# A change to a kernel

A Trainium2 kernel in raw Bass. Each change is traced through the code before it is run; then its result is given, and at the end why.

## The inputs

From the reference program:

~~~python
kernel_name = 'mk_lm_tower_d1_tok_ids256_r4_cce5fc'
~~~

The reference program's inputs, by name, type and shape:

~~~text
x: int32 [128, 128]
L0_tok_emb_table: float32 [129, 64]
L0_tok_W_in: float32 [64, 64]
L0_tok_b_oah: float32 [64]
L0_attn_w_qkv: float32 [768, 64]
L0_attn_w_out: float32 [64, 256]
L0_attn_b_out: float32 [64]
L0_ffn_gamma: float32 [64]
L0_ffn_beta: float32 [64]
L0_ffn_Wr: float32 [64, 8]
L0_ffn_br: float32 [8]
L0_ffn_W1: float32 [8, 64, 128]
L0_ffn_b1: float32 [8, 128]
L0_ffn_W2: float32 [8, 128, 64]
L0_ffn_b2: float32 [8, 64]
~~~

## The kernel

This version passes the check below. Parts that the changes do not touch are left out, as marked.

~~~python
from contextlib import ExitStack
import concourse.bass as bass
from concourse import mybir
F32 = mybir.dt.float32
F32R = mybir.dt.float32r
BF16 = mybir.dt.bfloat16
I32 = mybir.dt.int32
ALU = mybir.AluOpType
ACT = mybir.ActivationFunctionType
AX = mybir.AxisListType
B, T, C = 128, 128, 64
HEADS, DH = 4, 64
E, H = 8, 128
GB = 4
NG = B // GB
GT = GB * T
VROWS = T + 1
ROW = 3 * C // 2 + C
SCALE = DH ** -0.5
EPS_LN = 1e-5
EPS_NRM = 1e-12
BIG = 3.0e38
def live(unit, count=NG):
    return not isinstance(unit, int) or 0 <= unit < count
def ge(eng, sem, value):
    if not isinstance(value, int) or value > 0:
        eng.wait_ge(sem, value)
def build_program(nc, x, emb_ext, w_in_t, b_oah, w_qkv, w_out_t, b_out, gamma, beta, w_r, b_r,
                  w1, b1_t, w2, b2, out):
    with ExitStack() as ctx:
        def sb(name, shape, dt=F32):
            return ctx.enter_context(nc.sbuf_tensor(name, shape, dt))
        def ps(name):
            return ctx.enter_context(nc.psum_tensor(name, [128, 512], F32))
        def sem(name):
            return ctx.enter_context(nc.semaphore(name))
        def ring(name, shape, dt=F32, n=2):
            return [sb(f"{name}{i}", shape, dt) for i in range(n)]
        ident = sb("ident", [128, 128])
# ... lines 40 to 42 left out
        minus_half = sb("minus_half", [128, GB])
# ... lines 44 to 46 left out
        maskT = sb("maskT", [T, B])
        start_f = sb("start_f", [1, B])
        start_i = sb("start_i", [1, B], I32)
        emb_f = sb("emb_f", [128, 2, C])
        emb_rest = sb("emb_rest", [128, 2, C])
        emb_tab = sb("emb_tab", [128, 2, ROW])
        emb0 = sb("emb0", [1, C])
        emb0_sq = sb("emb0_sq", [1, C])
        nrm0 = sb("nrm0", [C, B])
        w_in_sb = sb("w_in_sb", [C, C])
        b_oah_bc = sb("b_oah_bc", [128, C])
        b_out_bc = sb("b_out_bc", [128, C])
        qkv = sb("qkv", [DH, 3 * HEADS, 2, C])
        wo = sb("wo", [DH, HEADS, C])
        m_hi = sb("m_hi", [128, HEADS * C], F32R)
        m_lo = sb("m_lo", [128, HEADS * C], F32R)
# ... lines 63 to 65 left out
        w1_hi = sb("w1_hi", [128, E, H], F32R)
        w1_lo = sb("w1_lo", [128, E, H], F32R)
        b1_sb = sb("b1_sb", [H, E])
        w2_sb = sb("w2_sb", [H, E, C])
        b2_diag = sb("b2_diag", [GB * E, GB * C])
        wr_f = sb("wr_f", [128, E])
        wr_split = sb("wr_split", [128, 2, E], F32R)
        br_bc = sb("br_bc", [128, E])
        gamma2 = sb("gamma2", [128, 1])
        beta2 = sb("beta2", [128, 1])
        descend = sb("descend", [128, GB, E])
        resid = sb("resid", [T, B, C])
        ids = ring("ids", [128, GT], I32)
        pe_rows = ring("pe_rows", [T, GB, ROW])
        rel = ring("rel", [T, GB, T], BF16)
        n2 = ring("n2", [C, GB])
        n2g = ring("n2g", [C, GB])
        rn = ring("rn", [C, GB])
        p1s = ring("p1s", [C, GT])
        cnt = ring("cnt", [T, GB])
        rcnt = ring("rcnt", [T, GB])
        h0 = ring("h0", [T, GB, C])
        hcur = ring("hcur", [T, GB, C])
        hsum = ring("hsum", [T, GB])
        nmean = ring("nmean", [T, GB])
# ... lines 91 to 95 left out
        xn = ring("xn", [T, GB, 2, C])
# ... lines 97 to 108 left out
        xs2 = ring("xs2", [128, GT], F32R)
# ... lines 110 to 128 left out
        hT = ring("hT", [H, E, GT])
# ... lines 130 to 133 left out
        table = nc.dram_tensor("table", (256, ROW), F32, kind="Internal").ap()
        S = [ps("psS0"), ps("psS1")]
        PT = [ps("psT0"), ps("psT1")]
        O = [ps("psO0"), ps("psO1")]
        M = [ps("psM0"), ps("psM1")]
        s_ld_x, s_ld_emb, s_ld_att, s_ld_ffn = (sem(n) for n in ("ld_x", "ld_emb", "ld_att", "ld_ffn"))
        s_const, s_zero, s_one = sem("const"), sem("zero"), sem("one")
        s_causal = sem("causal_done")
        s_xflt, s_xT, s_keyT, s_len, s_start, s_startf = (sem(n) for n in ("xflt", "xTd", "keyT", "len", "start", "startf"))
        s_emb, s_table, s_e0, s_n0, s_nrm0 = (sem(n) for n in ("emb", "tabled", "e0", "n0", "nrm0d"))
        s_fold, s_split, s_w1 = sem("fold"), sem("split"), sem("w1split")
        s_b2z = sem("b2z")
        s_ids = [sem("ids_a"), sem("ids_b")]
        s_rows = [sem("rows_a"), sem("rows_b")]
        (s_rel, pe_n2, s_n2, s_n2g, s_rn, pe_p1, s_p1s, pe_o1, s_cnt, s_rcnt, s_h0, s_h, s_hsum, s_nmean,
         s_xc, s_sq, s_vsum, s_var, s_rstd, s_xn, s_base_h) = (
            sem(f"a_{n}") for n in ("rel", "pe_n2", "n2", "n2g", "rn", "pe_p1", "p1s", "pe_o1", "cnt", "rcnt", "h0",
                                    "h", "hsum", "nmean", "xc", "sq", "vsum", "var", "rstd", "xn", "base_h"))
# ... lines 152 to 155 left out
        (b_hsum, b_nmean, b_xc, b_sq, b_vsum, b_var, b_rstd, b_xn, bpe_d, b_xT, b_xhi, b_xs) = (
            sem(f"b_{n}") for n in ("hsum", "nmean", "xc", "sq", "vsum", "var", "rstd", "xn", "pe_d", "xT", "xhi", "xs"))
        (bpe_lg, b_lg, b_top, b_eq, b_rank, b_best, b_hot1, b_rest, b_top2, b_eq2, b_rank2, b_best2, b_hot2,
         b_gap, b_th, b_wfirst, b_hdif, b_hmul, b_w, bpe_wT, b_wT, bpe_yb, b_base) = (
            sem(f"b_{n}") for n in ("pe_lg", "lg", "top", "eq", "rank", "best", "hot1", "rest", "top2", "eq2", "rank2",
                                    "best2", "hot2", "gap", "th", "wfirst", "hdif", "hmul", "w", "pe_wT", "wT",
                                    "pe_yb", "base"))
        (bpe_l1, b_gelu, bpe_y, b_prod, b_moe, b_final) = (
            sem(f"b_{n}") for n in ("pe_l1", "gelu", "pe_y", "prod", "moe", "out"))
        s_heads2 = sem("a_heads2")
        b_whalf, b_lg_part = sem("b_whalf"), sem("b_lg_part")
        s_store = [sem("store_a"), sem("store_b")]
        block = ctx.enter_context(nc.Block())
        ids_flat = x.rearrange("b t -> (b t)")
        LOOP_A = (4, 30)
        STEPS_A = NG + 2
        LOOP_B = (4, 32)
        HALVES = (0, 64)
        FFN_LOADED = 16 * (11 + GB)
        STEPS_B = NG + 3
        def sweep(eng, step, loop, steps):
            for k in range(loop[0]):
                step(k, k % 2)
            with eng.Fori(loop[0] // 2, loop[1] // 2) as i:
                step(2 * i, 0)
                step(2 * i + 1, 1)
            for k in range(loop[1], steps):
                step(k, k % 2)
        @block.sync
        def _(sp):
            sp.dma_start(x_int[:], x).then_inc(s_ld_x, 16)
            sp.dma_start(emb_f[:], emb_ext.rearrange("(c p) n -> p c n", p=128)).then_inc(s_ld_emb, 16)
            sp.dma_start(emb0[:], emb_ext[T:T + 1, :]).then_inc(s_ld_emb, 16)
            for d in range(2):
                sp.dma_start(qkv[:, :, d, :], w_qkv.rearrange("(c e) d -> e c d", e=DH)).then_inc(s_ld_att, 16)
            sp.dma_start(wo[:], w_out_t.rearrange("(h e) o -> e h o", e=DH)).then_inc(s_ld_att, 16)
            sp.dma_start(w_in_sb[:], w_in_t).then_inc(s_ld_att, 16)
            sp.dma_start(b_oah_bc[:], b_oah.partition_broadcast(128)).then_inc(s_ld_att, 16)
            sp.dma_start(b_out_bc[:], b_out.partition_broadcast(128)).then_inc(s_ld_att, 16)
            sp.wait_ge(s_emb, 1)
            sp.dma_start(table.rearrange("(c p) n -> p c n", p=128), emb_tab[:]).then_inc(s_table, 16)
            sp.wait_ge(s_table, 16)
            sp.wait_ge(s_start, 1)
            def step(k, par):
                ge(sp, s_rel, k - 1)
                sp.dma_start(ids[par][:], ids_flat[bass.ds(k * GT, GT)].partition_broadcast(128)) \
                  .then_inc(s_ids[par], 16)
                ge(sp, pe_p1, k - 1)
                for b in range(GB):
                    first = sp.value_load(start_i[0:1, bass.ds(k * GB + b, 1)], min_val=0, max_val=T)
                    sp.dma_start(pe_rows[par][:, b, :], table[bass.ds(first, T), :]).then_inc(s_rows[par], 16)
            sweep(sp, step, (2, NG), NG)
            def store(k, par):
                ge(sp, b_final, k + 1)
                sp.dma_start(out[bass.ds(k * GB, GB)].rearrange("b t c -> t b c"), yout[par][:]) \
                  .then_inc(s_store[par], 16)
            sweep(sp, store, (2, NG), NG)
            for par in range(2):
                sp.wait_ge(s_store[par], 16 * NG // 2)
        @block.gpsimd
        def _(pool):
# ... lines 217 to 222 left out
            pool.affine_select(out=causal[:], in_=causal[:], compare_op=ALU.is_ge, fill=0.0, base=0,
                               pattern=[[-1, T]], channel_multiplier=1).then_inc(s_causal, 1)
            pool.memset(b2_diag[:], 0.0).then_inc(s_b2z, 1)
            pool.dma_start(w1_f[0:C], w1.rearrange("e d h -> d e h")).then_inc(s_ld_ffn, 16)
            pool.dma_start(w1_f[C:128], w1.rearrange("e d h -> d e h")).then_inc(s_ld_ffn, 16)
            pool.dma_start(b1_sb[:], b1_t).then_inc(s_ld_ffn, 16)
            pool.dma_start(w2_sb[:], w2.rearrange("e h c -> h e c")).then_inc(s_ld_ffn, 16)
            pool.dma_start(br_bc[:], b_r.partition_broadcast(128)).then_inc(s_ld_ffn, 16)
            for d in range(2):
                pool.dma_start(wr_f[d * C:d * C + C], w_r).then_inc(s_ld_ffn, 16)
                pool.dma_start(gamma2[d * C:d * C + C], gamma.unsqueeze(1)).then_inc(s_ld_ffn, 16)
                pool.dma_start(beta2[d * C:d * C + C], beta.unsqueeze(1)).then_inc(s_ld_ffn, 16)
            pool.wait_ge(s_b2z, 1)
            for b in range(GB):
                pool.dma_start(b2_diag[b * E:b * E + E, b * C:b * C + C], b2).then_inc(s_ld_ffn, 16)
            pool.wait_ge(s_split, 1)
            pool.wait_ge(s_ld_att, 96)
            def add_pair(m_attn, col, par):
                ge(pool, s_on, 2 * m_attn + 2)
                ge(pool, s_attn, m_attn - 1)
                pool.tensor_tensor(heads2[par][:], onorm[par][:, :, 0:2, :], onorm[par][:, :, 2:4, :], ALU.add) \
                    .then_inc(s_heads2, 1)
                pool.wait_ge(s_heads2, m_attn + 1)
                ge(pool, s_h1, m_attn - 1)
                pool.tensor_tensor(attn[par][:], heads2[par][:, :, 0, :], heads2[par][:, :, 1, :], ALU.add) \
                    .then_inc(s_attn, 1)
                pool.wait_ge(s_attn, m_attn + 1)
                dst = resid[:, bass.ds(col, 2), :]
                pool.tensor_tensor(dst, dst, attn[par][:], ALU.add).then_inc(s_h1, 1)
            def step(k, par):
                a = k - 2
                if live(k):
                    ge(pool, s_p1s, k - 1)
                    pool.wait_ge(s_n2g, k + 1)
                    pool.tensor_tensor(rn[par][:], n2g[par][:], minus_half[0:C, :], ALU.pow).then_inc(s_rn, 1)
                if live(a - 1):
                    ge(pool, s_base_h, a)
                    add_pair(2 * (a - 1), (a - 1) * GB, 0)
                if live(k):
                    pool.wait_ge(s_h0, k + 1)
                    ge(pool, s_hsum, k - 1)
                    ge(pool, s_base_h, k - 1)
                    pool.tensor_tensor(hcur[par][:], h0[par][:], b_oah_bc[:].unsqueeze(1).broadcast_to([T, GB, C]),
                                       ALU.add).then_inc(s_h, 1)
                    pool.wait_ge(s_h, k + 1)
                    pool.tensor_tensor(resid[:, bass.ds(k * GB, GB), :], hcur[par][:],
                                       b_out_bc[:].unsqueeze(1).broadcast_to([T, GB, C]), ALU.add).then_inc(s_base_h, 1)
                    pool.wait_ge(s_nmean, k + 1)
                    ge(pool, s_xn, k - 1)
                    pool.tensor_tensor(xc[par][:], hcur[par][:], nmean[par][:].unsqueeze(2).broadcast_to([T, GB, C]),
                                       ALU.add).then_inc(s_xc, 1)
                    ge(pool, s_vsum, k - 1)
                    pool.wait_ge(s_xc, k + 1)
                    pool.tensor_tensor(sq[par][:], xc[par][:], xc[par][:], ALU.mult).then_inc(s_sq, 1)
                if live(a - 1):
                    add_pair(2 * (a - 1) + 1, (a - 1) * GB + 2, 1)
                if live(k):
                    pool.wait_ge(s_var, k + 1)
                    pool.tensor_tensor(rstd[par][:], var[par][:], minus_half[:], ALU.pow).then_inc(s_rstd, 1)
            sweep(pool, step, LOOP_A, STEPS_A + 1)
            def expert_step(k, par):
                opp = 1 - par
                if live(k):
                    pool.wait_ge(b_nmean, k + 1)
                    ge(pool, b_xn, k - 1)
                    pool.tensor_tensor(xc[par][:], resid[:, bass.ds(k * GB, GB), :],
                                       nmean[par][:].unsqueeze(2).broadcast_to([T, GB, C]), ALU.add).then_inc(b_xc, 1)
                    ge(pool, b_vsum, k - 1)
                    pool.wait_ge(b_xc, k + 1)
                    pool.tensor_tensor(sq[par][:], xc[par][:], xc[par][:], ALU.mult).then_inc(b_sq, 1)
                if live(k - 2):
                    g = k - 2
                    pool.wait_ge(b_th, g + 1)
                    pool.tensor_tensor(whalf[par][:], th[par][:], half[:], ALU.mult).then_inc(b_whalf, 1)
                    pool.wait_ge(b_whalf, g + 1)
                    ge(pool, b_hmul, g - 1)
                    pool.tensor_tensor(wfirst[par][:], whalf[par][:], half[:], ALU.add).then_inc(b_wfirst, 1)
                    pool.wait_ge(b_hot2, g + 1)
                    pool.tensor_tensor(hdif[par][:], hot1[par][:], hot2[par][:], ALU.subtract).then_inc(b_hdif, 1)
                    pool.wait_ge(b_hdif, g + 1)
                    pool.wait_ge(b_wfirst, g + 1)
                    pool.tensor_tensor(hmul[par][:], hdif[par][:],
                                       wfirst[par][:].unsqueeze(2).broadcast_to([T, GB, E]), ALU.mult).then_inc(b_hmul, 1)
                    ge(pool, b_prod, 4 * (g - 1))
                    ge(pool, bpe_wT, g - 1)
                    pool.wait_ge(b_hmul, g + 1)
                    pool.tensor_tensor(wfull[par][:], hmul[par][:], hot2[par][:], ALU.add).then_inc(b_w, 1)
                if live(k):
                    pool.wait_ge(b_var, k + 1)
                    pool.tensor_tensor(rstd[par][:], var[par][:], minus_half[:], ALU.pow).then_inc(b_rstd, 1)
                if live(k - 3):
                    g = k - 3
                    pool.wait_ge(b_moe, 4 * (g + 1))
                    pool.wait_ge(b_base, g + 1)
                    ge(pool, s_store[opp], 8 * (g - opp))
                    pool.tensor_tensor(yout[opp][:], moe[opp][:], base[opp][:], ALU.add).then_inc(b_final, 1)
            pool.wait_ge(s_xn, NG)
            sweep(pool, expert_step, LOOP_B, STEPS_B)
        @block.tensor
        def _(pe):
            pe.wait_ge(s_const, 1)
            pe.wait_ge(s_xflt, 1)
            pe.transpose(M[0][:, 0:B], x_flt[:], ident[:]).then_inc(s_xT, 1)
            pe.wait_ge(s_keyT, 2)
            pe.matmul(M[1][0:1, 0:B], ones_col[:], maskT[:], start=True, stop=True).then_inc(s_len, 1)
            pe.wait_ge(s_startf, 1)
            pe.wait_ge(s_e0, 1)
            pe.matmul(O[0][0:C, 0:B], emb0_sq[:], start_f[:], start=True, stop=True).then_inc(s_n0, 1)
            pe.wait_ge(s_ld_att, 96)
            for h in range(HEADS):
                pe.matmul(S[0][:, h * C:h * C + C], qkv[:, h, :, :], qkv[:, HEADS + h, 0, :], start=True, stop=True)
            for h in range(HEADS):
                last = pe.matmul(S[1][:, h * C:h * C + C], qkv[:, 2 * HEADS + h, :, :], wo[:, h, :],
                                 start=True, stop=True)
            last.then_inc(s_fold, 1)
            pe.wait_ge(s_split, 1)
            pe.wait_ge(s_nrm0, 1)
            pe.wait_ge(s_keyT, 3)
            def dots(s, b, par, a):
                q = b % 2
                if b == 0:
                    ge(pe, s_z, a + 1)
                ge(pe, s_exp, s - 1)
                for p in range(2):
                    last = pe.matmul(S[q][:, 2 * p * T:2 * p * T + 2 * T], z[p][par][:, b * T:b * T + T],
                                     xdiag[par][:, b, :, :], start=True, stop=True)
                last.then_inc(pe_dots, 1)
            def turn(s, q):
                ge(pe, s_exp, s + 1)
                ge(pe, s_pt, s - 1)
                for h in range(HEADS):
                    last = pe.transpose(PT[q][:, h * T:h * T + T], prob[q][:, h, :], ident[:])
                last.then_inc(pe_t, 1)
            def weigh(s, b, par, g):
                q = b % 2
                if b == 0:
                    ge(pe, s_u01, g + 1)
                    ge(pe, s_u23, g + 1)
                ge(pe, s_pt, s + 1)
                ge(pe, s_on, s - 1)
                for h in range(HEADS):
                    for t in HALVES:
                        last = pe.matmul(O[q][t:t + 64, h * (C + 1):(h + 1) * (C + 1)], probT[q][:, h, t:t + 64],
                                         u[par][:, b, h, :], start=True, stop=True)
                last.then_inc(pe_v, 1)
            def step(k, par):
                a, opp = k - 2, 1 - par
                if live(a):
                    dots(4 * a, 0, par, a)
                if live(k):
                    rows = pe_rows[par][:].bitcast(BF16)
                    pe.wait_ge(s_rows[par], 32 * (k - par) + 64)
                    ge(pe, s_u01, k - 1)
                    for b in range(GB):
                        last = pe.matmul(M[1][0:C, b:b + 1], pe_rows[par][:, b, 3 * C // 2:ROW],
                                         maskT[:, bass.ds(k * GB + b, 1)], start=True, stop=True)
                    last.then_inc(pe_n2, 1)
                    pe.wait_ge(s_rel, k + 1)
                    ge(pe, s_u23, k - 1)
                    ge(pe, s_h0, k)
                    for b in range(GB):
                        for part in range(3):
                            last = pe.matmul(M[0][0:C, b * T:b * T + T], rows[:, b, part * C:part * C + C],
                                             rel[par][:, b, :], start=(part == 0), stop=(part == 2))
                    last.then_inc(pe_p1, 1)
                if live(a - 1):
                    turn(4 * a - 1, 1)
                    weigh(4 * a - 2, 2, opp, a - 1)
                if live(k - 1):
                    pe.wait_ge(s_xn, k)
                    ge(pe, s_n2, k + 1 if live(k) else 0)
                    for b in range(GB):
                        last = pe.transpose(M[1][:, b * T:b * T + T], xn[opp][:, b, :, :], ident[:])
                    last.then_inc(pe_d, 1)
                if live(a):
                    dots(4 * a + 1, 1, par, a)
                if live(a):
                    turn(4 * a, 0)
                if live(k):
                    pe.wait_ge(s_p1s, k + 1)
                    for b in range(GB):
                        pe.matmul(M[0][:, GB * C + b:GB * C + b + 1], rel[par][:, b, :], ones_bf[:], start=True, stop=True)
                    for b in range(GB):
                        for t in HALVES:
                            last = pe.matmul(M[0][t:t + 64, b * C:b * C + C], p1s[par][:, b * T + t:b * T + t + 64],
                                             w_in_sb[:], start=True, stop=True)
                    last.then_inc(pe_o1, 1)
                if live(a - 1):
                    weigh(4 * a - 1, 3, opp, a - 1)
                if live(a):
                    dots(4 * a + 2, 2, par, a)
                    turn(4 * a + 1, 1)
# ... lines 415 to 428 left out
                if live(k - 1):
                    pe.wait_ge(s_z, k)
                    for half, done in ((0, pe_u01), (1, pe_u23)):
                        bank = M[1 - half]
                        for b in range(2):
# ... lines 434 to 436 left out
                            last = pe.matmul(dst, xs[opp][:, tok:tok + T], n_lo[:], start=False, stop=True)
                        last.then_inc(done, 1)
                if live(a):
                    weigh(4 * a + 1, 1, par, a)
# ... lines 441 to 445 left out
            pe.wait_ge(s_u23, NG)
            pe.wait_ge(s_ld_ffn, FFN_LOADED)
            pe.wait_ge(s_w1, 2)
            L, Y, Dp, Lg, Wb = S, O, PT[0], PT[1], M[0]
            def expert_step(k, par):
                opp = 1 - par
                for e in range(E):
                    if live(k - 2):
                        g, n = k - 2, 8 * (k - 2) + e
                        if e == 0:
                            pe.wait_ge(b_xs, g + 1)
                        ge(pe, b_gelu, n - 1)
                        pe.matmul(L[e % 2][:], w1_hi[:, e, :], xs2[par][:], start=True, stop=False)
                        pe.matmul(L[e % 2][:], w1_lo[:, e, :], xs2[par][:], start=False, stop=True).then_inc(bpe_l1, 1)
                    if e == 1 and live(k - 1):
                        pe.wait_ge(b_xn, k)
                        ge(pe, b_xT, k - 1)
                        for b in range(GB):
                            last = pe.transpose(Dp[:, b * T:b * T + T], xn[opp][:, b, :, :], ident[:])
                        last.then_inc(bpe_d, 1)
                    if e == 5 and live(k - 1):
                        pe.wait_ge(b_xs, k)
                        ge(pe, b_lg, k - 1)
                        for b in range(GB):
                            last = pe.matmul(Lg[:, b * 2 * E:(b + 1) * 2 * E], xs2[opp][:, b * T:b * T + T], wr_split[:],
                                             start=True, stop=True)
                        last.then_inc(bpe_lg, 1)
                    if e == 5 and live(k - 2):
                        pe.wait_ge(b_w, k - 1)
                        ge(pe, b_base, k - 2)
                        pe.transpose(Wb[0:GB * E, 256:256 + T], wfull[par][:], ident[:]).then_inc(bpe_wT, 1)
                    if e == 7 and live(k - 2):
                        pe.wait_ge(b_wT, k - 1)
                        pe.matmul(Wb[:, 0:GB * C], wT[par][:], b2_diag[:], start=True, stop=True).then_inc(bpe_yb, 1)
                    if live(k - 3):
                        g, b = k - 3, e // 2
                        if e == 0:
                            pe.wait_ge(b_gelu, 8 * (g + 1))
                        if e % 2 == 0:
                            ge(pe, b_prod, 4 * g + b - 1)
                        for i in range(4 * (e % 2), 4 * (e % 2) + 4):
                            for t in HALVES:
                                last = pe.matmul(Y[b % 2][t:t + 64, i * C:i * C + C],
                                                 hT[opp][:, i, b * T + t:b * T + t + 64], w2_sb[:, i, :],
                                                 start=True, stop=True)
                        if e % 2:
                            last.then_inc(bpe_y, 1)
            sweep(pe, expert_step, LOOP_B, STEPS_B)
        @block.scalar
        def _(act):
            def exps(s, q):
                ge(act, s_nmax, s + 1)
                ge(act, pe_t, s - 1)
                for h in range(HEADS):
                    last = act.activation(prob[q][:, h, :], S[q][:, h * T:h * T + T], ACT.Exp, bias=nmax[q][:, h:h + 1])
                last.then_inc(s_exp, 1)
            def take_turned(s, q):
                ge(act, pe_t, s + 1)
                ge(act, pe_v, s - 1)
                act.copy(probT[q][:], PT[q][:].rearrange("p (h i) -> p h i", h=HEADS)).then_inc(s_pt, 1)
            act.wait_ge(s_split, 1)
            def step(k, par):
                a, opp = k - 2, 1 - par
                if live(a):
                    exps(4 * a, 0)
                if live(a - 1):
                    take_turned(4 * a - 1, 1)
                if live(k - 1):
                    act.wait_ge(pe_d, k)
                    ge(act, pe_dots, 4 * (k - 2))
                    ge(act, s_xs, k - 2)
                    src = M[1][:].rearrange("p (b t) -> p b t", b=GB)
                    act.copy(xdiag[opp][0:C, :, 0, :], src[0:C])
                    act.copy(xdiag[opp][C:128, :, 1, :], src[C:128]).then_inc(s_xdiag, 1)
                if live(a):
                    exps(4 * a + 1, 1)
                if live(a):
                    take_turned(4 * a, 0)
                if live(a):
                    exps(4 * a + 2, 0)
                if live(k - 1):
                    act.wait_ge(pe_z, k)
                    ge(act, pe_dots, 4 * (k - 2))
                    act.copy(z[0][opp][:], M[1][:])
                    act.copy(z[1][opp][:], M[0][:]).then_inc(s_z, 1)
                if live(a):
                    take_turned(4 * a + 1, 1)
                if live(a):
                    exps(4 * a + 3, 1)
                if live(k - 1):
                    act.wait_ge(pe_u01, k)
                    ge(act, pe_v, 4 * (k - 2))
                    act.copy(u[opp][:, 0:2, :, 0:C], M[1][:].rearrange("p (b h c) -> p b h c", b=2, h=HEADS)) \
                       .then_inc(s_u01, 1)
                    act.wait_ge(pe_u23, k)
                    act.copy(u[opp][:, 2:4, :, 0:C], M[0][:].rearrange("p (b h c) -> p b h c", b=2, h=HEADS)) \
                       .then_inc(s_u23, 1)
                if live(a):
                    take_turned(4 * a + 2, 0)
            sweep(act, step, LOOP_A, STEPS_A + 1)
            act.wait_ge(s_ld_ffn, FFN_LOADED)
            def expert_step(k, par):
                opp = 1 - par
                for e in range(E):
                    if live(k - 2):
                        g, n = k - 2, 8 * (k - 2) + e
                        act.wait_ge(bpe_l1, n + 1)
                        if e % 2 == 0:
                            ge(act, bpe_y, 4 * (g - 1))
                        act.activation(hT[par][:, e, :], L[e % 2][:], ACT.Gelu, bias=b1_sb[:, e:e + 1]).then_inc(b_gelu, 1)
                    if e == 2 and live(k - 1):
                        act.wait_ge(bpe_d, k)
                        ge(act, b_xs, k - 2)
                        act.activation(xT[opp][:], Dp[:], ACT.Identity, scale=gamma2[:], bias=beta2[:]).then_inc(b_xT, 1)
                    if e == 3 and live(k - 2):
                        g = k - 2
                        act.wait_ge(b_gap, g + 1)
                        ge(act, b_wfirst, g - 1)
                        act.activation(th[par][:], gap[par][:], ACT.Tanh, scale=0.5).then_inc(b_th, 1)
                    if e == 6 and live(k - 2):
                        act.wait_ge(bpe_wT, k - 1)
                        ge(act, bpe_yb, k - 3)
                        act.copy(wT[par][:], Wb[0:GB * E, 256:256 + T]).then_inc(b_wT, 1)
            L, Dp, Wb = S, PT[0], M[0]
            sweep(act, expert_step, LOOP_B, STEPS_B)
        @block.vector
        def _(dve):
            dve.memset(ones_col[:], 1.0)
            dve.memset(ones_bf[:], 1.0)
            dve.memset(minus_half[:], -0.5)
            dve.memset(half[:], 0.5)
            dve.memset(emb_tab[:], 0.0)
            for r in range(2):
                dve.memset(xdiag[r][:], 0.0)
                dve.memset(u[r][:, :, :, C:C + 1], 1.0)
            for w in (m_lo, n_lo):
                dve.memset(w[C:128].bitcast(F32), 0.0)
# ... lines 583 to 588 left out
            dve.wait_ge(s_xT, 1)
            dve.tensor_scalar(maskT[:], M[0][:, 0:B], 0.0, None, ALU.not_equal).then_inc(s_keyT, 1)
            dve.tensor_scalar(key[:], M[0][:, 0:B], 0.0, -0.5, ALU.is_equal, ALU.mult).then_inc(s_keyT, 1)
            dve.wait_ge(s_keyT, 2)
# ... lines 593 to 598 left out
            dve.wait_ge(s_ld_emb, 32)
            dve.tensor_tensor(emb0_sq[:], emb0[:], emb0[:], ALU.mult).then_inc(s_e0, 1)
            parts = emb_tab[:].bitcast(BF16)
            dve.tensor_copy(parts[:, :, 0:C], emb_f[:]).then_inc(chain, 1)
# ... lines 603 to 606 left out
            dve.tensor_copy(parts[:, :, C:2 * C], emb_rest[:]).then_inc(chain, 1)
            dve.wait_ge(chain, 3)
            dve.tensor_tensor(emb_rest[:], emb_rest[:], parts[:, :, C:2 * C], ALU.subtract).then_inc(chain, 1)
            dve.wait_ge(chain, 4)
            dve.tensor_copy(parts[:, :, 2 * C:3 * C], emb_rest[:]).then_inc(s_emb, 1)
            dve.wait_ge(s_n0, 1)
            dve.tensor_copy(nrm0[:], O[0][0:C, 0:B]).then_inc(s_nrm0, 1)
            dve.wait_ge(s_fold, 1)
            dve.tensor_scalar(m_hi[:], S[0][:, 0:HEADS * C], SCALE, None, ALU.mult)
            dve.tensor_copy(n_hi[:], S[1][:, 0:HEADS * C]).then_inc(chain, 1)
            dve.wait_ge(chain, 5)
            dve.scalar_tensor_tensor(m_lo[0:C], S[0][0:C, 0:HEADS * C], SCALE, m_hi[0:C].bitcast(F32), ALU.mult, ALU.subtract)
            dve.tensor_tensor(n_lo[0:C], S[1][0:C, 0:HEADS * C], n_hi[0:C].bitcast(F32), ALU.subtract).then_inc(s_split, 1)
            def relation(k, par):
                dve.wait_ge(s_ids[par], 8 * (k - par) + 16)
                ge(dve, pe_o1, k - 1)
                for b in range(GB):
                    last = dve.scalar_tensor_tensor(rel[par][:, b, :], ids[par][:, b * T:b * T + T],
                                                    key[:, bass.ds(k * GB + b, 1)], causal[:], ALU.is_equal, ALU.mult)
                last.then_inc(s_rel, 1)
            def maxima(s, q):
                ge(dve, pe_dots, s + 1)
                ge(dve, s_exp, s - 1)
                dve.tensor_reduce(nmax[q][:], S[q][:].rearrange("p (h j) -> p h j", h=HEADS), AX.X, ALU.max,
                                  negate=True).then_inc(s_nmax, 1)
            def combine(s, b, freed):
                q, m, half = b % 2, b // 2, b % 2
                ge(dve, pe_v, s + 1)
                src = O[q][:, 0:HEADS * (C + 1)].rearrange("p (h c) -> p h c", h=HEADS)
                ge(dve, s_on, s - 1)
                if half == 0:
                    ge(dve, s_heads2, freed)
                dve.reciprocal(rden[q][:], src[:, :, C]).then_inc(s_rden, 1)
                ge(dve, s_rden, s + 1)
                dve.tensor_tensor(onorm[m][:, half], src[:, :, 0:C], rden[q][:].unsqueeze(2).broadcast_to([T, HEADS, C]),
                                  ALU.mult).then_inc(s_on, 1)
            dve.wait_ge(s_causal, 1)
            dve.wait_ge(s_keyT, 3)
            relation(0, 0)
            def step(k, par):
                a, opp = k - 2, 1 - par
                if live(a):
                    maxima(4 * a, 0)
                if live(k):
                    dve.wait_ge(pe_n2, k + 1)
                    dve.tensor_tensor(n2[par][:], M[1][0:C, 0:GB], nrm0[:, bass.ds(k * GB, GB)], ALU.add).then_inc(s_n2, 1)
                    ge(dve, s_rn, k - 1)
                    dve.wait_ge(s_n2, k + 1)
                    dve.tensor_scalar(n2g[par][:], n2[par][:], EPS_NRM ** 2, None, ALU.max).then_inc(s_n2g, 1)
                if live(k + 1):
                    relation(k + 1, opp)
                if live(a - 1):
                    combine(4 * a - 2, 2, 2 * a - 2)
                if live(k):
                    dve.wait_ge(pe_p1, k + 1)
                    dve.wait_ge(s_rn, k + 1)
                    ge(dve, pe_o1, k - 1)
                    dve.tensor_tensor(p1s[par][:].rearrange("p (b t) -> p b t", b=GB),
                                      M[0][0:C, :].rearrange("p (b t) -> p b t", b=GB),
                                      rn[par][:].unsqueeze(2).broadcast_to([C, GB, T]), ALU.mult).then_inc(s_p1s, 1)
                if live(a):
                    maxima(4 * a + 1, 1)
                if live(k - 1):
                    dve.wait_ge(s_xdiag, k)
                    ge(dve, pe_u23, k - 2)
                    xs_v = xs[opp][:].rearrange("p (b t) -> p b t", b=GB)
# ... lines 673 to 728 left out
            def bcast(t, n):
                return t[:].unsqueeze(2).broadcast_to([T, GB, n])
            def route_logits(g, r):
                dve.wait_ge(bpe_lg, g + 1)
                ge(dve, b_lg, g)
                parts = Lg[:, 0:2 * GB * E].rearrange("p (b w e) -> p b w e", b=GB, w=2)
                dve.tensor_tensor(lg_part[:], parts[:, :, 1, :], br_bc[:].unsqueeze(1).broadcast_to([T, GB, E]), ALU.add) \
                   .then_inc(b_lg_part, 1)
            def route_logits_sum(g, r):
                ge(dve, b_rest, g - 1)
                dve.wait_ge(b_lg_part, g + 1)
                parts = Lg[:, 0:2 * GB * E].rearrange("p (b w e) -> p b w e", b=GB, w=2)
                dve.tensor_tensor(lg[r][:], lg_part[:], parts[:, :, 0, :], ALU.add).then_inc(b_lg, 1)
            def route_top(g, r):
                ge(dve, b_gap, g - 1)
                dve.wait_ge(b_lg, g + 1)
                dve.tensor_reduce(top[r][:], lg[r][:], AX.X, ALU.max).then_inc(b_top, 1)
            def route_equal(g, r):
                ge(dve, b_rank2, g - 1)
                dve.wait_ge(b_top, g + 1)
                dve.tensor_tensor(eq[r][:], lg[r][:], bcast(top[r], E), ALU.is_equal).then_inc(b_eq, 1)
            def route_rank(g, r):
                ge(dve, b_hot2, g - 1)
                dve.wait_ge(b_eq, g + 1)
                dve.tensor_tensor(rank[r][:], eq[r][:], descend[:], ALU.mult).then_inc(b_rank, 1)
            def route_best(g, r):
                dve.wait_ge(b_rank, g + 1)
                dve.tensor_reduce(best[r][:], rank[r][:], AX.X, ALU.max).then_inc(b_best, 1)
            def route_hot(g, r):
                ge(dve, b_hdif, g - 1)
                dve.wait_ge(b_best, g + 1)
                dve.tensor_tensor(hot1[r][:], rank[r][:], bcast(best[r], E), ALU.is_equal).then_inc(b_hot1, 1)
            def route_rest(g, r):
                ge(dve, b_eq2, g - 1)
                dve.wait_ge(b_hot1, g + 1)
                dve.scalar_tensor_tensor(rest[r][:], hot1[r][:], -BIG, lg[r][:], ALU.mult, ALU.add).then_inc(b_rest, 1)
            def route_top2(g, r):
                dve.wait_ge(b_rest, g + 1)
                dve.tensor_reduce(top2[r][:], rest[r][:], AX.X, ALU.max).then_inc(b_top2, 1)
            def route_equal2(g, r):
                dve.wait_ge(b_top2, g + 1)
                dve.tensor_tensor(eq[r][:], rest[r][:], bcast(top2[r], E), ALU.is_equal).then_inc(b_eq2, 1)
                ge(dve, b_th, g - 1)
                dve.tensor_tensor(gap[r][:], top[r][:], top2[r][:], ALU.subtract).then_inc(b_gap, 1)
            def route_rank2(g, r):
                dve.wait_ge(b_eq2, g + 1)
                dve.tensor_tensor(rank[r][:], eq[r][:], descend[:], ALU.mult).then_inc(b_rank2, 1)
            def route_best2(g, r):
                dve.wait_ge(b_rank2, g + 1)
                dve.tensor_reduce(best[r][:], rank[r][:], AX.X, ALU.max).then_inc(b_best2, 1)
            def route_hot2(g, r):
                ge(dve, b_w, g - 1)
                dve.wait_ge(b_best2, g + 1)
                dve.tensor_tensor(hot2[r][:], rank[r][:], bcast(best[r], E), ALU.is_equal).then_inc(b_hot2, 1)
            def mix(g, b, r):
                s, q = 4 * g + b, b % 2
                dve.wait_ge(bpe_y, s + 1)
                dve.wait_ge(b_w, g + 1)
                ge(dve, b_moe, s - 1)
                dve.tensor_tensor(prod[q][:], Y[q][:].rearrange("p (e c) -> p e c", e=E),
                                  wfull[r][:, b, :].unsqueeze(2).broadcast_to([T, E, C]), ALU.mult).then_inc(b_prod, 1)
            def mix_sum(g, b, r):
                s, q = 4 * g + b, b % 2
                if b == 0:
                    ge(dve, b_final, g - 1)
                dve.wait_ge(b_prod, s + 1)
                dve.tensor_reduce(moe[r][:, b, :], prod[q][:].rearrange("p e c -> p c e"), AX.X, ALU.add) \
                   .then_inc(b_moe, 1)
# ... lines 797 to 877 left out
def kernel(x, L0_tok_emb_table, L0_tok_W_in, L0_tok_b_oah, L0_attn_w_qkv, L0_attn_w_out, L0_attn_b_out,
# ... lines 879 to 892 left out
    args = [nc.dram_tensor(name, a.shape, mybir.dt.from_np(a.dtype), kind="ExternalInput").ap()
            for name, a in arrays.items()]
    out = nc.dram_tensor("out", (B, T, C), F32, kind="ExternalOutput").ap()
# ... lines 896 to 899 left out
~~~

## The check

Each version is built for the chip and then run in the instruction-level simulator with its race detector on. The run must end, and the outputs must be finite and agree with the reference within bounds. A version can fail by a data race, a semaphore race, a deadlock, NaN or inf, wrong values, a read of memory that it has not written, or a refusal by the build. The simulator fills memory that was never written with NaN and refuses most reads of bytes that still belong to an earlier tile. The race detector takes semaphore waits and drains, with what follows from them, as order. Queue order serves between TensorE's matmuls and transposes, except in the row-tile case below; on another engine it does not order a compute instruction's write after an earlier compute instruction's read, whatever the distance. It also counts as data races, when nothing orders them, two engines on one PSUM bank and 32-partition quadrant, reads included; two matmuls from different row tiles of one tiling mode into one bank and quadrant; and two Pool instructions in which different Q7 cores both read or both write the same 16 partitions, the cores being counted from each operand's start partition. A wait on an engine's compute instruction covers its earlier compute instructions. Most reads of SBUF or PSUM bytes last written under another tensor's name are refused, padding included.

## Change 1, to the kernel above

~~~diff
--- before.py
+++ after.py
@@ -52,8 +52,8 @@
         emb_tab = sb("emb_tab", [128, 2, ROW])
         emb0 = sb("emb0", [1, C])
         emb0_sq = sb("emb0_sq", [1, C])
-        nrm0 = sb("nrm0", [C, B])
-        w_in_sb = sb("w_in_sb", [C, C])
+        nrm0 = sb("nrm0", [128, B // 2])
+        w_in2 = sb("w_in2", [128, C])
         b_oah_bc = sb("b_oah_bc", [128, C])
         b_out_bc = sb("b_out_bc", [128, C])
         qkv = sb("qkv", [DH, 3 * HEADS, 2, C])
@@ -78,10 +78,11 @@
         ids = ring("ids", [128, GT], I32)
         pe_rows = ring("pe_rows", [T, GB, ROW])
         rel = ring("rel", [T, GB, T], BF16)
-        n2 = ring("n2", [C, GB])
-        n2g = ring("n2g", [C, GB])
-        rn = ring("rn", [C, GB])
-        p1s = ring("p1s", [C, GT])
+        maskg = ring("maskg", [T, GB])
+        n2 = ring("n2", [128, GB // 2])
+        n2g = ring("n2g", [128, GB // 2])
+        rn = ring("rn", [128, GB // 2])
+        p1s = ring("p1s", [128, GB // 2 * T])
         cnt = ring("cnt", [T, GB])
         rcnt = ring("rcnt", [T, GB])
         h0 = ring("h0", [T, GB, C])
@@ -162,7 +163,7 @@
                                     "pe_yb", "base"))
         (bpe_l1, b_gelu, bpe_y, b_prod, b_moe, b_final) = (
             sem(f"b_{n}") for n in ("pe_l1", "gelu", "pe_y", "prod", "moe", "out"))
-        s_heads2 = sem("a_heads2")
+        s_heads2, s_maskg = sem("a_heads2"), sem("a_maskg")
         b_whalf, b_lg_part = sem("b_whalf"), sem("b_lg_part")
         s_store = [sem("store_a"), sem("store_b")]
         block = ctx.enter_context(nc.Block())
@@ -189,7 +190,8 @@
             for d in range(2):
                 sp.dma_start(qkv[:, :, d, :], w_qkv.rearrange("(c e) d -> e c d", e=DH)).then_inc(s_ld_att, 16)
             sp.dma_start(wo[:], w_out_t.rearrange("(h e) o -> e h o", e=DH)).then_inc(s_ld_att, 16)
-            sp.dma_start(w_in_sb[:], w_in_t).then_inc(s_ld_att, 16)
+            for d in range(2):
+                sp.dma_start(w_in2[d * C:d * C + C], w_in_t).then_inc(s_ld_att, 16)
             sp.dma_start(b_oah_bc[:], b_oah.partition_broadcast(128)).then_inc(s_ld_att, 16)
             sp.dma_start(b_out_bc[:], b_out.partition_broadcast(128)).then_inc(s_ld_att, 16)
             sp.wait_ge(s_emb, 1)
@@ -236,7 +238,7 @@
             for b in range(GB):
                 pool.dma_start(b2_diag[b * E:b * E + E, b * C:b * C + C], b2).then_inc(s_ld_ffn, 16)
             pool.wait_ge(s_split, 1)
-            pool.wait_ge(s_ld_att, 96)
+            pool.wait_ge(s_ld_att, 112)
             def add_pair(m_attn, col, par):
                 ge(pool, s_on, 2 * m_attn + 2)
                 ge(pool, s_attn, m_attn - 1)
@@ -249,12 +251,19 @@
                 pool.wait_ge(s_attn, m_attn + 1)
                 dst = resid[:, bass.ds(col, 2), :]
                 pool.tensor_tensor(dst, dst, attn[par][:], ALU.add).then_inc(s_h1, 1)
+            def mask_columns(k, par):
+                ge(pool, pe_n2, k - 1)
+                pool.tensor_copy(maskg[par][:], maskT[:, bass.ds(k * GB, GB)]).then_inc(s_maskg, 1)
+            pool.wait_ge(s_keyT, 1)
+            mask_columns(0, 0)
             def step(k, par):
                 a = k - 2
                 if live(k):
                     ge(pool, s_p1s, k - 1)
                     pool.wait_ge(s_n2g, k + 1)
-                    pool.tensor_tensor(rn[par][:], n2g[par][:], minus_half[0:C, :], ALU.pow).then_inc(s_rn, 1)
+                    pool.tensor_tensor(rn[par][:], n2g[par][:], minus_half[:, 0:GB // 2], ALU.pow).then_inc(s_rn, 1)
+                if live(k + 1):
+                    mask_columns(k + 1, 1 - par)
                 if live(a - 1):
                     ge(pool, s_base_h, a)
                     add_pair(2 * (a - 1), (a - 1) * GB, 0)
@@ -327,8 +336,11 @@
             pe.matmul(M[1][0:1, 0:B], ones_col[:], maskT[:], start=True, stop=True).then_inc(s_len, 1)
             pe.wait_ge(s_startf, 1)
             pe.wait_ge(s_e0, 1)
-            pe.matmul(O[0][0:C, 0:B], emb0_sq[:], start_f[:], start=True, stop=True).then_inc(s_n0, 1)
-            pe.wait_ge(s_ld_att, 96)
+            starts = start_f[:].rearrange("o (m d) -> o d m", d=2)
+            for d in range(2):
+                last = pe.matmul(O[0][d * C:d * C + C, 0:B // 2], emb0_sq[:], starts[:, d], start=True, stop=True)
+            last.then_inc(s_n0, 1)
+            pe.wait_ge(s_ld_att, 112)
             for h in range(HEADS):
                 pe.matmul(S[0][:, h * C:h * C + C], qkv[:, h, :, :], qkv[:, HEADS + h, 0, :], start=True, stop=True)
             for h in range(HEADS):
@@ -372,17 +384,20 @@
                 if live(k):
                     rows = pe_rows[par][:].bitcast(BF16)
                     pe.wait_ge(s_rows[par], 32 * (k - par) + 64)
+                    pe.wait_ge(s_maskg, k + 1)
                     ge(pe, s_u01, k - 1)
                     for b in range(GB):
-                        last = pe.matmul(M[1][0:C, b:b + 1], pe_rows[par][:, b, 3 * C // 2:ROW],
-                                         maskT[:, bass.ds(k * GB + b, 1)], start=True, stop=True)
+                        d = b % 2 * C
+                        last = pe.matmul(M[1][d:d + C, b // 2:b // 2 + 1], pe_rows[par][:, b, 3 * C // 2:ROW],
+                                         maskg[par][:, b:b + 1], start=True, stop=True)
                     last.then_inc(pe_n2, 1)
                     pe.wait_ge(s_rel, k + 1)
                     ge(pe, s_u23, k - 1)
                     ge(pe, s_h0, k)
                     for b in range(GB):
+                        d, m = b % 2 * C, b // 2
                         for part in range(3):
-                            last = pe.matmul(M[0][0:C, b * T:b * T + T], rows[:, b, part * C:part * C + C],
+                            last = pe.matmul(M[0][d:d + C, m * T:m * T + T], rows[:, b, part * C:part * C + C],
                                              rel[par][:, b, :], start=(part == 0), stop=(part == 2))
                     last.then_inc(pe_p1, 1)
                 if live(a - 1):
@@ -403,9 +418,10 @@
                     for b in range(GB):
                         pe.matmul(M[0][:, GB * C + b:GB * C + b + 1], rel[par][:, b, :], ones_bf[:], start=True, stop=True)
                     for b in range(GB):
+                        d, m = b % 2 * C, b // 2
                         for t in HALVES:
-                            last = pe.matmul(M[0][t:t + 64, b * C:b * C + C], p1s[par][:, b * T + t:b * T + t + 64],
-                                             w_in_sb[:], start=True, stop=True)
+                            last = pe.matmul(M[0][t:t + 64, b * C:b * C + C], p1s[par][d:d + C, m * T + t:m * T + t + 64],
+                                             w_in2[d:d + C], start=True, stop=True)
                     last.then_inc(pe_o1, 1)
                 if live(a - 1):
                     weigh(4 * a - 1, 3, opp, a - 1)
@@ -449,47 +465,46 @@
             L, Y, Dp, Lg, Wb = S, O, PT[0], PT[1], M[0]
             def expert_step(k, par):
                 opp = 1 - par
-                for e in range(E):
-                    if live(k - 2):
-                        g, n = k - 2, 8 * (k - 2) + e
-                        if e == 0:
-                            pe.wait_ge(b_xs, g + 1)
-                        ge(pe, b_gelu, n - 1)
-                        pe.matmul(L[e % 2][:], w1_hi[:, e, :], xs2[par][:], start=True, stop=False)
-                        pe.matmul(L[e % 2][:], w1_lo[:, e, :], xs2[par][:], start=False, stop=True).then_inc(bpe_l1, 1)
-                    if e == 1 and live(k - 1):
+                for b in range(GB):
+                    for e in (2 * b, 2 * b + 1):
+                        if live(k - 2):
+                            g, n = k - 2, 8 * (k - 2) + e
+                            if e == 0:
+                                pe.wait_ge(b_xs, g + 1)
+                            ge(pe, b_gelu, n - 1)
+                            pe.matmul(L[e % 2][:], w1_hi[:, e, :], xs2[par][:], start=True, stop=False)
+                            pe.matmul(L[e % 2][:], w1_lo[:, e, :], xs2[par][:], start=False, stop=True).then_inc(bpe_l1, 1)
+                    if b == 1 and live(k - 1):
                         pe.wait_ge(b_xn, k)
                         ge(pe, b_xT, k - 1)
-                        for b in range(GB):
-                            last = pe.transpose(Dp[:, b * T:b * T + T], xn[opp][:, b, :, :], ident[:])
+                        for i in range(GB):
+                            last = pe.transpose(Dp[:, i * T:i * T + T], xn[opp][:, i, :, :], ident[:])
                         last.then_inc(bpe_d, 1)
-                    if e == 5 and live(k - 1):
+                    if live(k - 3):
+                        g = k - 3
+                        if b == 0:
+                            pe.wait_ge(b_gelu, 8 * (g + 1))
+                        ge(pe, b_prod, 4 * g + b - 1)
+                        for e in range(E):
+                            for t in HALVES:
+                                last = pe.matmul(Y[b % 2][t:t + 64, e * C:e * C + C],
+                                                 hT[opp][:, e, b * T + t:b * T + t + 64], w2_sb[:, e, :],
+                                                 start=True, stop=True)
+                        last.then_inc(bpe_y, 1)
+                    if b == 2 and live(k - 1):
                         pe.wait_ge(b_xs, k)
                         ge(pe, b_lg, k - 1)
-                        for b in range(GB):
-                            last = pe.matmul(Lg[:, b * 2 * E:(b + 1) * 2 * E], xs2[opp][:, b * T:b * T + T], wr_split[:],
+                        for i in range(GB):
+                            last = pe.matmul(Lg[:, i * 2 * E:(i + 1) * 2 * E], xs2[opp][:, i * T:i * T + T], wr_split[:],
                                              start=True, stop=True)
                         last.then_inc(bpe_lg, 1)
-                    if e == 5 and live(k - 2):
+                    if b == 2 and live(k - 2):
                         pe.wait_ge(b_w, k - 1)
                         ge(pe, b_base, k - 2)
                         pe.transpose(Wb[0:GB * E, 256:256 + T], wfull[par][:], ident[:]).then_inc(bpe_wT, 1)
-                    if e == 7 and live(k - 2):
+                    if b == 3 and live(k - 2):
                         pe.wait_ge(b_wT, k - 1)
                         pe.matmul(Wb[:, 0:GB * C], wT[par][:], b2_diag[:], start=True, stop=True).then_inc(bpe_yb, 1)
-                    if live(k - 3):
-                        g, b = k - 3, e // 2
-                        if e == 0:
-                            pe.wait_ge(b_gelu, 8 * (g + 1))
-                        if e % 2 == 0:
-                            ge(pe, b_prod, 4 * g + b - 1)
-                        for i in range(4 * (e % 2), 4 * (e % 2) + 4):
-                            for t in HALVES:
-                                last = pe.matmul(Y[b % 2][t:t + 64, i * C:i * C + C],
-                                                 hT[opp][:, i, b * T + t:b * T + t + 64], w2_sb[:, i, :],
-                                                 start=True, stop=True)
-                        if e % 2:
-                            last.then_inc(bpe_y, 1)
             sweep(pe, expert_step, LOOP_B, STEPS_B)
         @block.scalar
         def _(act):
@@ -610,7 +625,7 @@
             dve.wait_ge(chain, 4)
             dve.tensor_copy(parts[:, :, 2 * C:3 * C], emb_rest[:]).then_inc(s_emb, 1)
             dve.wait_ge(s_n0, 1)
-            dve.tensor_copy(nrm0[:], O[0][0:C, 0:B]).then_inc(s_nrm0, 1)
+            dve.tensor_copy(nrm0[:], O[0][:, 0:B // 2]).then_inc(s_nrm0, 1)
             dve.wait_ge(s_fold, 1)
             dve.tensor_scalar(m_hi[:], S[0][:, 0:HEADS * C], SCALE, None, ALU.mult)
             dve.tensor_copy(n_hi[:], S[1][:, 0:HEADS * C]).then_inc(chain, 1)
@@ -649,7 +664,7 @@
                     maxima(4 * a, 0)
                 if live(k):
                     dve.wait_ge(pe_n2, k + 1)
-                    dve.tensor_tensor(n2[par][:], M[1][0:C, 0:GB], nrm0[:, bass.ds(k * GB, GB)], ALU.add).then_inc(s_n2, 1)
+                    dve.tensor_tensor(n2[par][:], M[1][:, 0:GB // 2], nrm0[:, bass.ds(k * (GB // 2), GB // 2)], ALU.add).then_inc(s_n2, 1)
                     ge(dve, s_rn, k - 1)
                     dve.wait_ge(s_n2, k + 1)
                     dve.tensor_scalar(n2g[par][:], n2[par][:], EPS_NRM ** 2, None, ALU.max).then_inc(s_n2g, 1)
@@ -661,9 +676,9 @@
                     dve.wait_ge(pe_p1, k + 1)
                     dve.wait_ge(s_rn, k + 1)
                     ge(dve, pe_o1, k - 1)
-                    dve.tensor_tensor(p1s[par][:].rearrange("p (b t) -> p b t", b=GB),
-                                      M[0][0:C, :].rearrange("p (b t) -> p b t", b=GB),
-                                      rn[par][:].unsqueeze(2).broadcast_to([C, GB, T]), ALU.mult).then_inc(s_p1s, 1)
+                    dve.tensor_tensor(p1s[par][:].rearrange("p (m t) -> p m t", m=GB // 2),
+                                      M[0][:, 0:GB // 2 * T].rearrange("p (m t) -> p m t", m=GB // 2),
+                                      rn[par][:].unsqueeze(2).broadcast_to([128, GB // 2, T]), ALU.mult).then_inc(s_p1s, 1)
                 if live(a):
                     maxima(4 * a + 1, 1)
                 if live(k - 1):
~~~

### Trace

**1. Hunks in order.**
- `nrm0` becomes [128, 64]; `w_in_sb` [64, 64] becomes `w_in2` [128, 64].
- New ring `maskg` [128, 4]; `n2`, `n2g`, `rn` become [128, 2]; `p1s` becomes [128, 256].
- New semaphore `s_maskg`.
- Sync: two loads into the halves of `w_in2`, each +16 on `s_ld_att`.
- Pool: `s_ld_att` wait 96 to 112; new `mask_columns`; `rn` takes `minus_half[:, 0:2]`.
- PE prologue: two matmuls into `O[0]` partition halves; wait 112.
- PE step: the `pe_n2` and `pe_p1` outputs move to partitions `d:d + C` of `M[1]` and `M[0]`; wait on `s_maskg`.
- PE step: the `pe_o1` matmuls take `p1s[par][d:d + C, ...]` and `w_in2[d:d + C]`.
- PE `expert_step` regrouped by `b`.
- DVE: `nrm0`, `n2`, `p1s` reads widen to 128 partitions.

**2. Does `s_ld_att` still count all loads?** There are 2 `qkv` + `wo` + 2 `w_in2` + 2 biases = 7 DMAs, and 7 × 16 = 112. The old count was 6 × 16 = 96, equal to the old constant. Both printed waits now ask for the full 112.

**3. `maskg`: written before it is read, free before it is rewritten?** `pool.wait_ge(s_keyT, 1)` precedes the first copy. The first `s_keyT` increment sits on the DVE write of `maskT`, and the second is on the same engine. `mask_columns(0, 0)` gives `s_maskg` = 1, and PE step 0 waits `k + 1` = 1. Pool step 0 writes group 1 into slot 1 (`s_maskg` = 2), where `ge(pool, pe_n2, 0)` is skipped on a fresh slot. Pool step 1 writes group 2 into slot 0 after `pe_n2 >= 1`, the end of group 0's reads. Step 10 writes group 11 into slot 1 after `pe_n2 >= 10`, which covers group 9. Step 30 writes group 31, columns 124:128, and step 31 has `live(32)` false. Inside the loop k ends at 29, so the highest dynamic columns are 120:124. Both operands start at partition 0 in SBUF, so each Q7 core keeps its own partitions.

**4. A wait cycle through `s_maskg`?** PE step k+1 needs Pool step k's copy. That copy follows `s_n2g >= k + 1`, which needs only `pe_n2` of PE step k, issued earlier on the PE queue. The prologue copy follows `s_split`, which PE also awaits before its sweep. The dependencies all point backwards.

**5. Do the indices agree?** `starts[:, d]` holds batches 2m + d, so `O[0][d*64:, m]` is batch 2m + d, and 128 × 64 elements are written before `dve.wait_ge(s_n0, 1)`. For group k, batch 4k + b has d = b % 2 and column 2k + b // 2, which matches `ds(k * 2, 2)` against `M[1][d:d + C, b // 2]`. At k = 31 that is columns 62:64. `M[0][d:d + C, m*T:...]` fills all partitions of columns 0:256, which is what the `p1s` multiply reads, with `rn[:, m]` in the same layout. `minus_half` is [128, 4] and fully set by memset.

**6. Accumulation groups in `M[0]`.** Each `b` runs parts 0 to 2 to completion before the next `start=True`. Group b = 2 clears bits in quadrants 0 and 1 after b = 0 has finished, and only bits are cleared, not data. These matmuls contract over 128 partitions, so all sit in row tile 0, and only the column tile changes. The same holds for the `pe_n2` matmuls. The two `O[0]` matmuls both read partition 0 and write different quadrants.

**7. The `pe_o1` matmuls: which row tile, which bank?** The lines are `pe.matmul(M[0][t:t + 64, b * C:b * C + C], p1s[par][d:d + C, ...], w_in2[d:d + C], ...)`. The Trainium skill, "TensorE: Matmul & The Clock Gate", states that the tile's row comes from the operands' SBUF start partition and its column from the output's start partition. Step k = 0 by hand:
- b = 0, t = 0: rows 0:64, output partitions 0:64, columns 0:64.
- b = 0, t = 64: rows 0:64, partitions 64:128, columns 0:64.
- b = 1, t = 0: rows 64:128, partitions 0:64, columns 64:128.
- b = 1, t = 64: rows 64:128, partitions 64:128, columns 64:128.
- b = 2 returns to rows 0:64, and b = 3 to rows 64:128.

All eight are 64 × 64 tiles of one tiling mode, and `M[0]` is [128, 512] fp32, a single 2 KiB bank. So (b = 0, t = 0) from row tile 0 and (b = 1, t = 0) from row tile 64 both write quadrants 0 and 1 of that bank. Does anything order them? The only wait is `pe.wait_ge(s_p1s, k + 1)` ahead of the whole block, and the only increment is `last.then_inc(pe_o1, 1)` after it. No wait or drain lies between b = 0 and b = 1, and the check does not accept queue order across row tiles. The Trainium skill, "PSUM — Partial Sum Buffer", states that different row tiles may not access one bank at once, that software must synchronise them, and that different addresses in one bank and quadrant still collide. Before the change every operand began at partition 0, so one row tile served all eight. The pair is now unordered on every schedule, first at k = 0.

**8. Operand legality there.** Both operands start at `d`, 0 or 64, and both are fp32 in SBUF. The outputs start at partition 0 or 64. `w_in2[64:128]` is written under its own name by the second DMA. The strided `starts[:, d]` steps along the free dimension only. Every tile position agrees with the start partitions, so the build has legal operands.

**9. Regrouped PE `expert_step`.** Per step the counts are unchanged: 8 `bpe_l1`, 4 `bpe_y`, and one each of the rest. Every wait moved with its block. New order: l1 e0, e1, Y0, l1 e2, e3, transpose `Dp`, Y1, e4, e5, Y2, `Lg`, `Wb` transpose, e6, e7, Y3, `Wb` matmul.
- ACT at e = 2 waits `bpe_d >= k`. PE reaches that transpose after l1 e3, which needs `b_gelu >= n - 1`, meaning gelu e1 done, and ACT does that earlier.
- Y1 needs `b_prod >= 4g`, from the previous group.
- l1 e4 needs gelu e2, issued before ACT's `bpe_d` wait.
- `ge(act, bpe_y, 4 * (g - 1))` is met by the previous step.

The Y operands start at partition 0, one row tile. The DVE `expert_step` order is left out, so its interplay with the later `Dp` transpose and the earlier Y2 and Y3 is not judged. This phase starts only after phase A.

**10. Left-out lines.** PE lines 415 to 428 and DVE lines 673 to 728 are untouched and not printed. The `h0` and `cnt` layout in `M[0]` (columns 0:256 and 256:260) is unchanged.

**11. Weighing.** The counts, the `maskg` ring and the new layouts close. The fault of step 7 is certain and is met in PE step 0, well before the expert phase, where any ordering trouble is at most possible. The forecast is a data race: a PSUM bank conflict on `M[0]` between matmuls from row tiles 0 and 64.

Verdict before the run: it fails with a data race (chance of passing: 4 in 100).

### Result

The version failed with a data race.

~~~text
PsumBankConflict: PSUM bank conflict (core 0): PE WRITE(psM0) and the earlier PE WRITE(psM0) both use PSUM bank 6, partitions 0-31, and nothing orders them: the earlier instruction is PE instruction #33 and engine PE is only synchronized with PE instructions through #28. PSUM collision: two Tensor Engine matmuls from different row tiles (stationary operands at SBUF partitions 0 and 64, tiling mode 64x64) write the same PSUM bank quadrant (partitions 0-63 and 0-63) without ordering. The PE array runs different row tiles of one tiling mode concurrently; on trn2 this is NRT error 1004 (PSUM_COLLISION) at 4 or more fp32 columns per matmul and silently wrong sums at 1-2 columns.
Prior Instruction I-1053 :  PE Matmult out=[dt.float32@psM0_set:[[512, 64], [1, 64]]] in=[dt.float32@w_in2_set:[[64, 64], [1, 64]], dt.float32@p1s0_set:[[256, 64], [1, 64]]] start_tensor_calc=True stop_tensor_calc=True tile_size=(64, 64) tile_position=(0, 0) 
Current Instruction I-1055 :  PE Matmult out=[dt.float32@psM0_set+64:[[512, 64], [1, 64]]] in=[dt.float32@w_in2_set+4096:[[64, 64], [1, 64]], dt.float32@p1s0_set+16384:[[256, 64], [1, 64]]] start_tensor_calc=True stop_tensor_calc=True tile_size=(64, 64) tile_position=(64, 0) 
~~~

## Trying a fix

Step 7 found it: instructions I-1053 and I-1055 are its b = 0 and b = 1 matmuls at t = 0, tile positions (0, 0) and (64, 0), both writing `psM0`, bank 6. The repair tried here supplies completion order between row tiles; no other printed pair needs it.

~~~diff
--- before.py
+++ after.py
@@ -164,5 +164,5 @@
         (bpe_l1, b_gelu, bpe_y, b_prod, b_moe, b_final) = (
             sem(f"b_{n}") for n in ("pe_l1", "gelu", "pe_y", "prod", "moe", "out"))
-        s_heads2, s_maskg = sem("a_heads2"), sem("a_maskg")
+        s_heads2, s_maskg, pe_even = sem("a_heads2"), sem("a_maskg"), sem("a_pe_even")
         b_whalf, b_lg_part = sem("b_whalf"), sem("b_lg_part")
         s_store = [sem("store_a"), sem("store_b")]
@@ -418,5 +418,8 @@
                     for b in range(GB):
                         pe.matmul(M[0][:, GB * C + b:GB * C + b + 1], rel[par][:, b, :], ones_bf[:], start=True, stop=True)
-                    for b in range(GB):
+                    for b in (0, 2, 1, 3):
+                        if b == 1:
+                            last.then_inc(pe_even, 1)
+                            pe.wait_ge(pe_even, k + 1)
                         d, m = b % 2 * C, b // 2
                         for t in HALVES:
~~~

Row tile 0 now finishes b = 0 and 2 before row tile 64 starts b = 1 and 3. The new count rises once per live step, matching `k + 1`. The next step's row tile 0 follows `s_h0`, hence `pe_o1`. The wait depends only on earlier PE work, so it closes no cycle. One semaphore is added. The remaining risk is the regrouped expert phase against left-out DVE waits; its printed dependencies still point backwards. Chance of passing: 86 in 100.

The patched version passed the check.

The pass confirms the added wait and, in the simulator only, the regrouped expert phase; it was not run on a chip. The patch cures the fault: `pe.wait_ge(pe_even, k + 1)` makes row tile 64 wait for row tile 0's completion. It gives up the overlap of those row tiles. That `s_h0` follows `pe_o1` was a guess at left-out DVE lines. The order b = 0, 2, 1, 3 leaves every output column in place.

## Why change 1 failed

The rule is in the message and in the Trainium skill, "PSUM — Partial Sum Buffer": different row tiles may not use one bank at once, and software must synchronise them. In the original kernel both operands started at partition 0, one row tile, so queue order protected the block.

A chip would be harmed: that page records error 1004 at 4 or more fp32 columns, and these write 64 (chip not run).

The trace in hindsight. Step 7 decided it, by listing the matmuls by hand. PE instruction #33 fits its k = 0: it follows 12 prologue instructions and 4 + 12 + 4 matmuls of step 0. One clause needs correction: step 4 says that `s_n2g >= k + 1` needs only `pe_n2` of PE step k, but DVE also waits `ge(dve, s_rn, k - 1)` and, in `maxima`, on `pe_dots` and `s_exp` before it; these waits also point backwards, so the step's conclusion stands. The result settles step 8: the build accepted the operands at partition 64. Step 9 left the regrouped `expert_step` unjudged because the DVE order is left out, and step 10 rested on unprinted PE and DVE lines. The failing run stopped before the expert phase. The patched version keeps that regrouping, `maskg` and the new layouts unchanged, so those doubts are closed for the simulator only.

To carry over. When a change moves matmul operands to a different SBUF start partition, list the row tile, bank and quadrant of each matmul in the block. Two row tiles of one tiling mode writing one bank and quadrant need a wait or a drain that orders them, directly or through other engines, even on disjoint columns.
